# A change to a kernel

A Trainium2 kernel in raw Bass. Each change is traced through the code before it is run; then its result is given, and at the end why.

## The inputs

From the reference program:

~~~python
kernel_name = 'mk_gnn_ffn_d2_gnn_r32_0a91ad'
~~~

The reference program's inputs, by name, type and shape:

~~~text
x: float32 [3125, 256]
src: int32 [50000]
dst: int32 [50000]
edge_type_16: int32 [50000]
L0_gnn_W_self: float32 [3, 256, 256]
L0_gnn_W_neigh: float32 [3, 256, 256]
L0_gnn_bias: float32 [3, 256]
L0_ffn_gamma: float32 [256]
L0_ffn_beta: float32 [256]
L0_ffn_Wr: float32 [256, 8]
L0_ffn_br: float32 [8]
L0_ffn_W1: float32 [8, 256, 512]
L0_ffn_b1: float32 [8, 512]
L0_ffn_W2: float32 [8, 512, 256]
L0_ffn_b2: float32 [8, 256]
L1_gnn_relvectors: float32 [16, 256]
L1_gnn_w_ih: float32 [768, 256]
L1_gnn_w_hh: float32 [768, 256]
L1_gnn_b_ih: float32 [768]
L1_gnn_b_hh: float32 [768]
L1_ffn_gate_w: float32 [256, 16]
L1_ffn_gate_b: float32 [16]
L1_ffn_w1: float32 [16, 256, 512]
L1_ffn_b1: float32 [16, 512]
L1_ffn_w2: float32 [16, 512, 256]
L1_ffn_b2: float32 [16, 256]
L1_ffn_gamma: float32 [256]
L1_ffn_beta: float32 [256]
~~~

## The kernel

This version passes the check below. Parts that the changes do not touch are left out, as marked.

~~~python
from contextlib import ExitStack
import numpy as np
import concourse.bass as bass
from concourse import mybir
F32 = mybir.dt.float32
F16 = mybir.dt.float16
I32 = mybir.dt.int32
ALU = mybir.AluOpType
ACT = mybir.ActivationFunctionType
AX = mybir.AxisListType
P = 128
N_NODES = 3125
D = 256
KD = D // P
# ... lines 15 to 17 left out
NP = NT * P
LAST = N_NODES - (NT - 1) * P
REL_ROW = -(-LAST // 32) * 32
EROWS = 80
ECOLS = N_EDGES // EROWS
BLOCK = 125
KB = ECOLS // BLOCK
# ... lines 25 to 29 left out
BANKS = 3
# ... lines 31 to 39 left out
KH = HID // P
LAYERS = 3
# ... lines 42 to 49 left out
BANK = 512
# ... lines 51 to 76 left out
def at_start(k):
    return isinstance(k, int) and k == 0
def tile_loop(engine, step, n=2, ahead=0, behind=0):
    first = max(1, -(-behind // n))
    whole = (NT - ahead) // n
# ... lines 82 to 92 left out
def rows(t):
    return bass.ds(t * P, P)
def used_rows(t, whole=False):
# ... lines 96 to 104 left out
def build_counts(nc, ins, cst, dr):
    with ExitStack() as ctx:
        sb = lambda n, s, d=F32: ctx.enter_context(nc.sbuf_tensor(n, s, d))
        sem = cst.semaphores.stage("graph_")
        pb = lambda n: ctx.enter_context(nc.psum_tensor(n, [P, BANK], F32))
# ... lines 110 to 125 left out
        first = sb("first", [EROWS, KB])
# ... lines 127 to 142 left out
        ps = [pb(f"ps_counts{i}") for i in range(2 * BANKS)]
# ... lines 144 to 148 left out
        beyond_ready, counted, block_ready, begin_ready = (sem("beyond_ready"), sem("counted"), sem("block_ready"),
                                                           sem("begin_ready"))
# ... lines 151 to 172 left out
        with nc.Block() as block:
            @block.sync
            def _(sp):
# ... lines 176 to 186 left out
                sp.dma_start(dr.x0[N_NODES:NP, :], zeros[0:NP - N_NODES, :]).then_inc(filled, 16)
                sp.wait_ge(filled, 16 * 2)
            @block.gpsimd
            def _(pool):
# ... lines 191 to 230 left out
                nc.gpsimd.memset(cst.counts[:, :, STEPS * WSTEP * WIN:NP], 0.0).then_inc(padded, 1)
            @block.vector
            def _(dve):
# ... lines 234 to 398 left out
                dve.sem_inc(slow_finished, 1)
# ... lines 400 to 408 left out
            def _(pe):
                pe.sem_inc(bank_done, BANKS * 2)
# ... lines 411 to 478 left out
            def _(act):
                act.dma_start(raw[:, 2], ins["edge_type_16"].rearrange("(p e) -> p e", p=EROWS)).then_inc(edge_loaded, 16)
                nc.scalar.preload_act_table(ACT.Copy)
                act.sem_inc(moved, BANKS * 2)
                def step(it, b):
                    for a in range(BANKS):
                        act.wait_ge(bank_done, (it + 2) * BANKS + a + 1)
                        nc.scalar.copy(cst.counts[:, :, bass.ds((it * BANKS + a) * SUB * WIN, SUB * WIN)].rearrange("p s (j n) -> p s j n", j=SUB),
                                       ps[b * BANKS + a][:, 0:SUB * PLACES].rearrange("p (j s n) -> p s j n", j=SUB, n=WIN)).then_inc(moved, 1)
# ... lines 488 to 505 left out
def load_layer(sp, ins, cst, layer):
    for k in range(KD):
        sp.dma_start(cst.layer_weights[:, k, 0:D], ins["L0_gnn_W_self"][layer, rows(k), :]).then_inc(cst.layer_loaded, 16)
        sp.dma_start(cst.layer_weights[:, k, D:2 * D], ins["L0_gnn_W_neigh"][layer, rows(k), :]).then_inc(cst.layer_loaded, 16)
    sp.dma_start(cst.layer_bias, ins["L0_gnn_bias"][layer].partition_broadcast(P)).then_inc(cst.layer_loaded, 16)
def project(nc, ins, cst, dr, layer, source, parts, room, stages, earlier, source_stored):
    norm = layer == 0
    sem = cst.semaphores.stage(f"proj{layer}_")
    weights, bias, w_loaded = cst.layer_weights, cst.layer_bias, cst.layer_loaded
    w_count = 16 * LAYER_LOADS * (layer + 1)
    B = 4
# ... lines 517 to 521 left out
    stored = [sem(f"stored{b}") for b in range(2)]
# ... lines 523 to 530 left out
    def load(sp, t, b, use):
        if source_stored is not None:
            sp.wait_ge(source_stored[b % 2], use * 32 + (b // 2 + 1) * 16)
        sp.dma_start(h[b], source[rows(t), :]).then_inc(h_loaded[b], 16)
    def sync(sp):
        def step(k, b):
            t = k * B + b
            if not past(t + B):
                sp.wait_ge(normed if norm else turned, t + 1)
                if source_stored is not None:
                    sp.sem_inc(row_free, 1)
                load(sp, t + B, b, k + 1)
            sp.wait_ge(own_ready, t + 1)
            sp.dma_start(dr.own[rows(t), :], own[b % 2][:]).then_inc(stored[b % 2], 16)
# ... lines 545 to 597 left out
    def vector(dve):
# ... lines 599 to 604 left out
        def step(k, buf):
# ... lines 606 to 617 left out
            if not early(t - 2):
                dve.wait_ge(stored[b], (k * 2 + buf // 2) * 16)
            nc.vector.tensor_tensor(own[b][:], ps_o[b][:, 0:D], bias, ALU.add).then_inc(own_ready, 1)
        dve.wait_ge(w_loaded, w_count)
        if earlier is not None:
            dve.wait_ge(earlier.lo_ready, NT)
            for b in range(2):
                dve.wait_ge(earlier.stored[b], 16 * uses(b))
# ... lines 626 to 642 left out
    stages.own_ready, stages.lo_ready, stages.stored = own_ready, lo_ready, stored
    return stages
def aggregate(nc, ins, cst, dr, tag, parts, target, room, stages, mine, earlier, following=None, relu=False, residual=None,
              mixture=None, next_layer=None):
    sem = cst.semaphores.stage(tag)
    own, total, out, ps = room.own_in, room.total, room.out, room.ps
    loaded = [sem(f"loaded{b}") for b in range(2)]
    stored = [sem(f"stored{b}") for b in range(2)]
    summed, taken, ready = sem("summed"), sem("taken"), sem("ready")
    if mixture is not None:
        E, router, router_bias, gamma, beta, logit = mixture
        before, inner, xn, xT, stats = room.before, room.inner, room.xn, room.xT, room.stats
        weights, bias, scale, shift = room.router, room.bias, room.scale, room.shift
# ... lines 656 to 663 left out
    def sync(sp):
        def load(t, b):
            sp.dma_start(own[b], dr.own[rows(t), :]).then_inc(loaded[b], 16)
            if residual is not None:
                sp.dma_start(before[b], residual[rows(t), :]).then_inc(loaded[b], 16)
        def store_tokens(u, b):
            sp.wait_ge(normed, u + 1)
            sp.dma_start(dr.tokens[rows(u), :], xn[b][:]).then_inc(tokens_stored[b], 16)
        def step(k, b):
# ... lines 673 to 676 left out
            sp.dma_start(target[rows(t), :], out[b][:]).then_inc(stored[b], 16)
# ... lines 678 to 681 left out
        for b in range(2):
            sp.wait_ge(mine.stored[b], 16)
# ... lines 684 to 686 left out
        if mixture is not None:
            sp.dma_start(weights[:], router.rearrange("(k p) e -> p k e", p=P)).then_inc(w_loaded, 16)
            for to, row in ((bias[:], router_bias), (scale, gamma), (shift, beta)):
                sp.dma_start(to, row.partition_broadcast(P)).then_inc(w_loaded, 16)
        for b in range(2):
            sp.wait_ge(mine.stored[b], 16 * uses(b))
        loop(sp, step)
        if mixture is not None:
            store_tokens(NT - 1, (NT - 1) % 2)
            for b in range(2):
                sp.wait_ge(stored[b], 16 * uses(b))
# ... lines 698 to 754 left out
    def vector(dve):
        def token(u, b, stores):
# ... lines 757 to 765 left out
            nc.vector.tensor_tensor(xn[b][:], inner[b][:], shift, ALU.add).then_inc(normed, 1)
        def keep_logit(u, b):
            dve.wait_ge(scored, u + 1)
            nc.vector.tensor_tensor(tile_of(logit, u), ps_l[b][:, 0:E], bias[:], ALU.add).then_inc(logit_ready, 1)
        def step(k, b):
            t = k * 2 + b
            dve.wait_ge(summed, t + 1)
            if not at_start(k):
                dve.wait_ge(stored[b], k * 16)
# ... lines 775 to 801 left out
        if earlier is not None:
            for b in range(2):
                dve.wait_ge(earlier.stored[b], 16 * uses(b))
        if mixture is not None:
            for b in range(2):
                dve.wait_ge(mine.stored[b], 16 * uses(b))
            dve.sem_inc(logit_ready, 2)
# ... lines 809 to 814 left out
    stages.taken, stages.stored = taken, stored
    return stages
def run_layers(nc, ins, cst, dr, parts, mixture):
    sources, targets = (dr.x0, dr.h1, dr.h2), (dr.h1, dr.h2, dr.x1)
    with ExitStack() as ctx:
        sb = lambda n, s, d=F32: ctx.enter_context(nc.sbuf_tensor("layer_" + n, s, d))
# ... lines 821 to 824 left out
        room.own_in, room.total, room.out = [a[:] for a in pair("own_in", [P, D])], pair("total", [P, D]), pair("out", [P, D])
        room.hn = [a[:] for a in room.total]
        room.before, room.scale, room.shift = cst.layer_rows[0:2], cst.layer_rows[2], cst.layer_rows[3]
        room.inner, room.xn, room.xT = room.rest, room.own, room.hT
        E, odd = mixture[0], cst.layer_rows[4]
        room.stats = [[odd[:, (i * 2 + b) * 10:(i * 2 + b + 1) * 10] for b in range(2)] for i in range(2)]
        room.router, room.bias = odd[:, 40:40 + KD * E].rearrange("p (k e) -> p k e", k=KD), odd[:, 40 + KD * E:40 + (KD + 1) * E]
        room.ps_t, room.ps_n, room.ps_o = bank("ps_t", [P, KD, P]), bank("ps_n", [P, BANK]), bank("ps_o", [P, BANK])
        room.ps = bank("ps", [P, 2 * D])
        projects, sums = [Stages() for _ in range(LAYERS)], [Stages() for _ in range(LAYERS)]
        for layer in range(LAYERS):
            first, last = layer == 0, layer == LAYERS - 1
# ... lines 837 to 869 left out
def tile_ends(nc, engine, plan, experts):
    _, ends = nc.values_load_multi_w_load_instructions(plan.bounds[0:1, experts, 1:2].rearrange("p e c -> p (e c)"),
                                                       engines=[engine.engine], min_val=1, max_val=plan.most)
    return ends
def route(nc, cst, dr, tag, E, logit, plan, expert_weights):
    with ExitStack() as ctx:
        sb = lambda n, s, d=F32: ctx.enter_context(nc.sbuf_tensor(tag + n, s, d))
        sem = cst.semaphores.stage(tag)
        pb = lambda n, s: ctx.enter_context(nc.psum_tensor(tag + n, s, F32))
# ... lines 879 to 886 left out
        chosen = sb("chosen", [P, 2, NT, E])
# ... lines 888 to 892 left out
        ends = sb("ends", [P, E])
# ... lines 894 to 908 left out
        consts, numbered = sem("consts"), sem("numbered")
# ... lines 910 to 912 left out
        with nc.Block(no_gpsimd_drain=True) as block:
# ... lines 914 to 943 left out
            def _(dve):
                dve.wait_ge(consts, 1)
                wide = lambda a: a.unsqueeze(2).to_broadcast([P, NT, E])
                for c in range(2):
# ... lines 948 to 955 left out
                    nc.vector.tensor_tensor(chosen[:, c], key[:], wide(least[:]), ALU.is_equal)
                    dve.drain()
                    if c == 0:
                        nc.vector.scalar_tensor_tensor(logit[:], chosen[:, c], -3e38, logit[:], ALU.mult, ALU.add)
                        dve.drain()
                nc.vector.tensor_tensor(either[:], chosen[:, 0], chosen[:, 1], ALU.add).then_inc(picked, 1)
# ... lines 962 to 973 left out
                dve.drain()
                nc.vector.tensor_tensor_scan(ends[:], ones[:], tiles[:], 0.0, ALU.mult, ALU.add)
                dve.drain()
# ... lines 977 to 982 stand in the diff
                dve.drain()
                nc.vector.scalar_tensor_tensor(upto[:], base[:].unsqueeze(2).to_broadcast([P, E, NT]), float(P), upto[:],
                                               ALU.mult, ALU.add)
# ... lines 986 to 990 left out
                for c in range(2):
                    nc.vector.tensor_tensor(chosen[:, c], slot[:], chosen[:, c], ALU.mult)
                dve.drain()
                nc.vector.tensor_reduce(slot_f[:], chosen[:], AX.X, ALU.add)
# ... lines 995 to 1014 left out
                nc.vector.reciprocal(plan.weight[0][:], least[:])
                dve.drain()
                nc.vector.tensor_tensor(plan.weight[1][:], plan.weight[0][:], ratio[:], ALU.mult)
# ... lines 1018 to 1022 left out
                nc.vector.tensor_scalar(second, ps_token[1][:, 0:MT], 0.0, float(NP), ALU.not_equal, ALU.mult)
# ... lines 1024 to 1034 left out
            def _(pool):
# ... lines 1036 to 1043 left out
                iota(spare_row[:], [[0, 1]], 1, 2 * NP - HALF)
                iota(number[:], [[1, P], [0, NT]], 0).then_inc(numbered, 1)
                pool.wait_ge(token_ready, 1)
                for b in range(2):
                    pool.indirect_dma_start(expert_weights.fetched[:, b, :], None, dr.tokens, bass.IndirectOffsetOnAxis(
                        ap=plan.token[:, b:b + 1], axis=0)).then_inc(expert_weights.fetch_done[b], 16)
def open_experts(ctx, nc, cst, tag, experts, w1, w2, b1, buffers, shelf=()):
    weights = Weights()
    sb = lambda n, s: ctx.enter_context(nc.sbuf_tensor(tag + n, s, F32))
    sem = cst.semaphores.stage(tag)
    homes = list(shelf) + [sb(f"rows{b}", [P, KH * D])[:] for b in range(2 * buffers - len(shelf))]
    weights.up = [homes[2 * b].rearrange("p (k h) -> p k h", k=KD) for b in range(buffers)]
    weights.down = [homes[2 * b + 1].rearrange("p (k d) -> p k d", k=KH) for b in range(buffers)]
    weights.b1, weights.b1_rows, weights.b1_loaded = b1, sb("b1_rows", [experts * KH, P]), sem("b1_loaded")
    weights.fetched, weights.fetch_done = sb("fetched", [P, 2, D]), [sem(f"fetch_done{b}") for b in range(2)]
# ... lines 1059 to 1061 left out
def load_expert(sp, weights, e, b):
    sp.dma_start(weights.up[b], weights.w1[bass.ds(e, 1)].rearrange("a (k p) h -> p (a k) h", p=P)).then_inc(
        weights.loaded[b], 16)
    sp.dma_start(weights.down[b], weights.w2[bass.ds(e, 1)].rearrange("a (k p) d -> p (a k) d", p=P)).then_inc(
        weights.loaded[b], 16)
def run_experts(nc, cst, dr, tag, weights, b2, function, plan):
    with ExitStack() as ctx:
        sb = lambda n, s, d=F32: ctx.enter_context(nc.sbuf_tensor(tag + n, s, d))
        sem = cst.semaphores.stage(tag)
        pb = lambda n, s: ctx.enter_context(nc.psum_tensor(tag + n, s, F32))
        E, B = weights.experts, weights.buffers
        up, down, w_loaded = weights.up, weights.down, weights.loaded
# ... lines 1074 to 1076 left out
        fetched, fetch_done = weights.fetched, weights.fetch_done
        x, x_ready = sb("x", [P, D]), sem("x_ready")
        index_ready, fetch_begun, fetch_ready = sem("index_ready"), sem("fetch_begun"), sem("fetch_ready")
        index, row = (sb(n, [P, 2], I32) for n in ("index", "row"))
# ... lines 1081 to 1083 left out
        ps_x, ps_y, ps_b = pb("ps_x", [P, KD, P]), pb("ps_y", [P, BANK]), pb("ps_b", [P, BANK])
        ps_h = [pb(f"ps_h{c}", [P, BANK]) for c in range(KH)]
        b1_turned, b2_loaded = sem("b1_turned"), sem("b2_loaded")
        x_turned, xT_ready = sem("x_turned"), sem("xT_ready")
        h_ready, hT_ready, y_product, y_ready = sem("h_ready"), sem("hT_ready"), sem("y_product"), sem("y_ready")
        y_stored, y_free = sem("y_stored"), sem("y_free")
        row_ready, store_begun = sem("row_ready"), sem("store_begun")
        most = max_tiles(E)
        def expert_loop(step, ends):
            for e in range(E):
                step(e, e // B, e % B, ends[e - 1] if e > 0 else 0, ends[e])
        with nc.Block(no_gpsimd_drain=True) as block:
            @block.sync
            def _(sp):
                sp.dma_start(b2_all[:], b2.partition_broadcast(P)).then_inc(b2_loaded, 16)
                for e in range(E - B):
                    sp.wait_ge(y_ready, plan.ends_sp[e] + 1)
# ... lines 1101 to 1107 stand in the diff
                    pool.sem_inc(fetch_ready, 1)
                    pool.wait_ge(index_ready, k * 2 + (b + 1))
                    pool.wait_ge(x_ready, k * 2 + (b + 1))
# ... lines 1111 to 1123 stand in the diff
                for b in range(2):
# ... lines 1125 to 1140 stand in the diff
                nc.tensor.transpose(ps_b[:, 0:E * KH], b1_rows[:], cst.ident[0:E * KH, 0:E * KH]).then_inc(b1_turned, 1)
                def turn(q):
                    pe.wait_ge(x_ready, q + 1)
# ... lines 1144 to 1147 left out
                def step(e, k, b, start, end):
                    with pe.Fori(start, end) as q:
# ... lines 1150 to 1157 left out
                        pe.wait_ge(y_ready, q + 1)
# ... lines 1159 to 1166 left out
            def _(act):
# ... lines 1168 to 1171 left out
                def step(e, k, b, start, end):
                    with act.Fori(start, end) as q:
                        for c in range(KH):
                            act.wait_ge(h_ready, q * KH + (c + 1))
                            nc.scalar.activation(hT[:, c, :], ps_h[c][:, 0:P], function,
                                                 bias=b1_col[:, bass.ds(e * KH + c, 1)]).then_inc(hT_ready, 1)
                        act.wait_ge(fetch_ready, q + 3)
                        act.wait_ge(x_turned, q + 2)
                        nc.scalar.copy(x[:], fetched[:, bass.ds(q % 2, 1), :].rearrange("p a d -> p (a d)")).then_inc(
                            x_ready, 1)
                expert_loop(step, plan.ends_act)
            @block.vector
            def _(dve):
                dve.sem_inc(y_ready, 1)
                nc.vector.tensor_copy(index[:], plan.token[:, 2:4]).then_inc(index_ready, 2)
                dve.wait_ge(fetch_ready, 1)
                nc.vector.tensor_copy(x[:], fetched[:, 0, :]).then_inc(x_ready, 1)
                dve.wait_ge(x_turned, 1)
                nc.vector.tensor_copy(xT[:], ps_x[:]).then_inc(xT_ready, 1)
                dve.wait_ge(fetch_ready, 2)
                nc.vector.tensor_copy(x[:], fetched[:, 1, :]).then_inc(x_ready, 1)
                dve.wait_ge(b2_loaded, 16)
                def step(e, k, b, start, end):
                    with dve.Fori(start, end) as q:
                        dve.wait_ge(x_turned, q + 2)
                        nc.vector.tensor_copy(xT[:], ps_x[:]).then_inc(xT_ready, 1)
                        dve.wait_ge(fetch_ready, q + 3)
                        nc.vector.tensor_copy(index[:, bass.ds(q % 2, 1)], plan.token[:, bass.ds(q + 4, 1)]).then_inc(index_ready, 1)
                        dve.wait_ge(y_product, q + 1)
                        dve.wait_ge(y_free, q + 1)
                        nc.vector.tensor_copy(row[:, bass.ds(q % 2, 1)], plan.row[:, bass.ds(q, 1)]).then_inc(row_ready, 1)
                        nc.vector.tensor_tensor(y[:, bass.ds(q % 2, 1), :].rearrange("p a d -> p (a d)"), ps_y[:, 0:D],
                                                b2_all[:, bass.ds(e, 1), :].rearrange("p a d -> p (a d)"),
                                                ALU.add).then_inc(y_ready, 1)
                end = 0
# ... lines 1207 to 1219 stand in the diff
    with ExitStack() as ctx:
        tag = "relate_"
        sb = lambda n, s, d=F32: ctx.enter_context(nc.sbuf_tensor(tag + n, s, d))
# ... lines 1223 to 1229 stand in the diff
        vectors = sb("vectors", [P, D])
        ps = [ctx.enter_context(nc.psum_tensor(tag + f"ps{b}", [P, 2 * D], F32)) for b in range(HEAD)]
        got = [sem(f"got{b}") for b in range(B)]
        stored, hn_stored, red_stored = ([sem(f"{n}{b}") for b in range(2)] for n in ("stored", "hn_stored", "red_stored"))
# ... lines 1234 to 1236 left out
        v_loaded, cleared, v_hi_ready, v_rest_ready, rels_ready = (sem("v_loaded"), sem("cleared"), sem("v_hi_ready"),
# ... lines 1238 to 1241 left out
        def sums_loop(engine, step):
            for t in range(HEAD + 2):
                step(t, t // 2, t % 2, t if t < HEAD else t % 2)
            with engine.Fori(HEAD // 2 + 1, NT // 2) as k:
                for b in range(2):
                    step(k * 2 + b, k, b, b)
            step(NT - 1, NT // 2, 0, 0)
        with nc.Block() as block:
            @block.sync
# ... lines 1251 to 1267 stand in the diff
                    sp.wait_ge(red_ready, t + 1)
# ... lines 1269 to 1275 stand in the diff
                sums_loop(sp, store_sums)
                for b in range(2):
                    sp.wait_ge(stored[b], 16 * uses(b))
                    sp.wait_ge(hn_stored[b], 16 * uses(b))
# ... lines 1280 to 1285 stand in the diff
                def source(s):
                    for d in range(HEAD):
                        last = nc.tensor.matmul(ps[d][:], cst.counts[:, bass.ds(s, 1), d * P:(d + 1) * P].rearrange("p a d -> p (a d)"),
                                                tile_of(parts, s), start=at_start(s), stop=isinstance(s, int) and s == NT - 1)
                        if isinstance(s, int) and s == NT - 1:
# ... lines 1291 to 1293 left out
                with pe.Fori(1, NT - 1) as s:
# ... lines 1295 to 1299 left out
                def step(t, k, b, bank):
                    if isinstance(t, int) and t < HEAD:
                        return
                    pe.wait_ge(red_ready, t - HEAD + 1 if isinstance(t, int) and t < HEAD + 2 else t - 1)
                    for s in range(NT):
                        last = nc.tensor.matmul(ps[bank][:], cst.counts[:, s, bass.ds(t * P, P)], parts[:, s, :],
# ... lines 1306 to 1309 left out
            def _(act):
# ... lines 1311 to 1334 left out
                act.wait_ge(v_loaded, 16)
                nc.scalar.copy(parts[rels, NT - 1, 0:D], vectors[rels, :]).then_inc(v_hi_ready, 1)
                act.wait_ge(v_rest_ready, 1)
                nc.scalar.activation(parts[rels, NT - 1, D:2 * D], rest[0][rels, :], ACT.Copy,
                                     scale=LO_SCALE).then_inc(rels_ready, 1)
            @block.vector
            def _(dve):
# ... lines 1342 to 1353 left out
                    nc.vector.tensor_tensor(rest[b][:], hn[b][:], tile_of(parts, u)[:, 0:D], ALU.subtract).then_inc(rest_ready, 1)
                def step(k, b):
                    t = k * B + b
# ... lines 1357 to 1371 stand in the diff
                        norm_of(t - 1, before_use, before_d)
                    dve.wait_ge(taken, t + 1)
                    nc.vector.bn_stats(small[d][:, 0:6], out[d][:])
# ... lines 1375 to 1388 left out
                dve.wait_ge(v_loaded, 16)
                nc.vector.tensor_tensor(rest[0][rels, :], vectors[rels, :], parts[rels, NT - 1, 0:D],
                                        ALU.subtract).then_inc(v_rest_ready, 1)
                def keep_sums(t, k, b, bank):
                    dve.wait_ge(summed, t + 1)
                    if early(t - 2):
                        dve.wait_ge(stored[b], 16 * uses(b))
                    else:
                        dve.wait_ge(red_stored[b], k * 16)
                    nc.vector.tensor_copy(mixed[b][:], ps[bank][:, 0:D])
                    dve.drain()
                    nc.vector.scalar_tensor_tensor(out[b][:], ps[bank][:, D:2 * D], 1.0 / LO_SCALE, mixed[b][:], ALU.mult,
# ... lines 1401 to 1403 left out
def combine(nc, cst, dr, tag, plan, tokens, base, gamma, output):
    with ExitStack() as ctx:
        sb = lambda n, s, d=F32: ctx.enter_context(nc.sbuf_tensor(tag + n, s, d))
# ... lines 1407 to 1413 stand in the diff
        ps = [ctx.enter_context(nc.psum_tensor(tag + f"ps{b}", [P, BANK], F32)) for b in range(B)]
        got = [sem(f"got{b}") for b in range(B)]
        stored = [sem(f"stored{b}") for b in range(2)]
        weights_ready, mixed, var_ready, std_ready = sem("weights_ready"), sem("mixed"), sem("var_ready"), sem("std_ready")
        inverted, centred, ready = sem("inverted"), sem("centred"), sem("ready")
        loop = lambda engine, step: tile_loop(engine, step, n=B, ahead=2, behind=B)
        buffer = lambda k, b: (k * 2 + b // 2, b % 2)
        with nc.Block() as block:
# ... lines 1422 to 1429 stand in the diff
                    if not past(t + B):
                        load(t + B, b)
                    if not early(t - 1):
                        store(t - 1, b - 1)
                def store(u, b):
                    sp.wait_ge(ready, u + 1)
                    if past(u + 1):
                        sp.dma_start(output[u * P:N_NODES, :], out[b % 2][0:LAST, :]).then_inc(stored[b % 2], 16)
                    else:
                        sp.dma_start(output[rows(u), :], out[b % 2][:]).then_inc(stored[b % 2], 16)
                for b in range(B):
                    load(b, b)
                    if b == 0:
                        sp.dma_start(scale[:], gamma.partition_broadcast(P)).then_inc(w_loaded, 16)
                tile_loop(sp, step, n=B, ahead=B, behind=2)
                store(NT - 1, NT - 1)
                for b in range(2):
                    sp.wait_ge(stored[b], 16 * uses(b))
            @block.tensor
# ... lines 1449 to 1460 stand in the diff
            def _(act):
                nc.scalar.preload_act_table(ACT.Sqrt)
                def spread_weights(t, b):
                    if not early(t - 2):
                        act.wait_ge(mixed, t - 1)
                    nc.scalar.activation(weigh[0][b][:], cst.ident[:], ACT.Copy, scale=plan.weight[0][:, bass.ds(t, 1)])
                    nc.scalar.activation(weigh[1][b][:], cst.ident[:], ACT.Copy,
                                         scale=plan.weight[1][:, bass.ds(t, 1)]).then_inc(weights_ready, 1)
# ... lines 1469 to 1478 left out
            def _(dve):
# ... lines 1480 to 1482 left out
                def norm_of(u, b):
                    nc.vector.scalar_tensor_tensor(normal[b % 2][:], ps[b][:, 0:D], small[b % 2][:, 6:7], scale[:], ALU.subtract,
                                                   ALU.mult).then_inc(centred, 1)
                def last_of(u, use, d):
                    dve.wait_ge(centred, u + 1)
                    dve.wait_ge(inverted, u + 1)
                    if not early(u - 2):
                        dve.wait_ge(stored[d], use * 16)
                    nc.vector.scalar_tensor_tensor(out[d][:], normal[d][:], small[d][:, 9:10], tile_of(base, u), ALU.mult,
                                                   ALU.add).then_inc(ready, 1)
                def step(k, b):
# ... lines 1494 to 1497 left out
                    dve.wait_ge(mixed, t + 1)
                    nc.vector.bn_stats(small[d][:, 0:6], ps[b][:, 0:D])
# ... lines 1500 to 1513 left out
def load_gru_rows(sp, ins, cst, w_rows):
    for i, n in enumerate(("L1_gnn_w_ih", "L1_gnn_w_hh")):
        sp.dma_start(w_rows[:, i], ins[n].rearrange("(g p) d -> p g d", p=P)).then_inc(cst.gru_rows_loaded, 16)
def gru(nc, ins, cst, dr, w_rows, sums, states, source, result, stats, E, router, router_bias, beta, tokens, logit):
    G = 3 * D
    GC = G // P
    with ExitStack() as ctx:
        sb = lambda n, s, d=F32: ctx.enter_context(nc.sbuf_tensor("gru_" + n, s, d))
        sem = cst.semaphores.stage("gru_")
        pb = lambda n, s: ctx.enter_context(nc.psum_tensor("gru_" + n, s, F32))
        B = 4
        wT = sb("wT", [P, 2, KD, G])
        bias = sb("bias", [P, 2, G])
        both = sb("both", [P, 2 * D])
        x = [[sb(f"x{b}_{i}", [P, D]) for i in range(2)] for b in range(B)]
        before = [sb(f"before{b}", [P, D]) for b in range(B)]
# ... lines 1530 to 1539 left out
        ps_t = [pb(f"ps_t{b}", [P, 2, KD, P]) for b in range(2)]
        ps_g = [pb(f"ps_g{b}", [P, 2 * D]) for b in range(2)]
        ps_n = [pb(f"ps_n{b}", [P, 2, D]) for b in range(2)]
        b_loaded, w_turned = sem("b_loaded"), sem("w_turned")
# ... lines 1544 to 1553 left out
        s_weights, s_bias, shift = sb("router", [P, KD, E]), sb("router_bias", [P, E]), sb("shift", [P, D])
        dev, inv = sb("dev", [P, NT]), sb("inv", [P, NT])
        scoreT = [sb(f"scoreT{b}", [P, KD, P]) for b in range(2)]
        ps_s, ps_l = pb("ps_s", [P, 2, KD, P]), pb("ps_l", [P, NT, E])
        turned_home = lambda u: ps_s[:, u % 2] if u < TAIL else ps_t[u % 2][:, 0]
        r_loaded, shift_loaded, kept, stored = sem("r_loaded"), sem("shift_loaded"), sem("kept"), sem("stored")
        measured, dev_ready, inv_ready = sem("measured"), sem("dev_ready"), sem("inv_ready")
        s_turned, sT_ready, scored = sem("s_turned"), sem("sT_ready"), sem("scored")
        parts_of = [slice(0, PART_A), slice(PART_A, PART_B), slice(PART_B, NT)]
# ... lines 1563 to 1570 stand in the diff
                        sp.wait_ge(used, t - (B - 1))
# ... lines 1572 to 1580 stand in the diff
                    sp.dma_start(dr.tokens[rows(u), :], tile_of(tokens, u)).then_inc(stored, 16)
                sp.wait_ge(stored, 16 * NT)
            @block.tensor
            def _(pe):
                pe.wait_ge(cst.gru_rows_loaded, 32)
                for n in range(2 * GC):
# ... lines 1587 to 1589 left out
                    for c in range(KD):
                        last = nc.tensor.transpose(w_banks[n % len(w_banks)][:, c * P:(c + 1) * P],
                                                   w_rows[:, i, g, c * P:(c + 1) * P], cst.ident[:])
# ... lines 1593 to 1601 left out
                def step(k, b):
# ... lines 1603 to 1606 left out
                    if not (at_start(k) and b < 2):
# ... lines 1608 to 1617 left out
                def turn_token(u, copied):
                    pe.wait_ge(kept, u + 1)
                    if copied > 0:
                        pe.wait_ge(sT_ready, copied)
                    for c in range(KD):
# ... lines 1623 to 1628 stand in the diff
                                                start=c == 0, stop=c == KD - 1, skip_group_check=True)
                    last.then_inc(scored, 1)
                def score_some(t):
                    for u in TURNED_AT.get(t - 1, ()):
                        score(u)
                    together = TURNED_AT.get(t, ())
# ... lines 1635 to 1641 stand in the diff
                        score_some(k * B + b)
                loop(pe, step_and_score)
                score_some(NT)
# ... lines 1645 to 1650 left out
            def _(act):
# ... lines 1652 to 1658 left out
                def deviation(i):
                    act.wait_ge(measured, i + 1)
                    nc.scalar.activation(dev[:, parts_of[i]], stats[:, parts_of[i], 1], ACT.Sqrt, bias=cst.eps[:]).then_inc(
# ... lines 1662 to 1667 left out
                def step(k, b):
                    t, d = k * B + b, b % 2
                    if not past(t + 1):
                        if not (at_start(k) and b == 0):
                            act.wait_ge(product, t)
                        copy_turned(t + 1, 1 - d)
                    if isinstance(t, int):
# ... lines 1675 to 1698 left out
            def _(dve):
# ... lines 1700 to 1702 left out
                dve.wait_ge(b_loaded, 32)
                nc.vector.tensor_tensor(both[:], bias[:, 0, 0:2 * D], bias[:, 1, 0:2 * D], ALU.add)
# ... lines 1705 to 1717 left out
                def step(k, b):
# ... lines 1719 to 1721 left out
                    nc.vector.tensor_tensor(hidden[d][:], ps_n[d][:, 1, :], bias[:, 1, 2 * D:G], ALU.add)
                    nc.vector.tensor_tensor(cand[d][:], ps_n[d][:, 0, :], bias[:, 0, 2 * D:G], ALU.add)
                    dve.drain()
                    dve.sem_inc(pre_ready, 1)
                    if not (at_start(k) and b == 0):
# ... lines 1727 to 1735 left out
                    if not isinstance(t, int):
                        return
                    for i, after in enumerate((PART_A, PART_B)):
                        if t == after:
                            dve.drain()
                            dve.sem_inc(measured, 1)
# ... lines 1742 to 1756 left out
                dve.sem_inc(measured, 1)
# ... lines 1758 to 1762 left out
                dve.wait_ge(r_loaded, 32)
                dve.wait_ge(scored, NT)
                nc.vector.tensor_tensor(logit[:], ps_l[:], s_bias[:].unsqueeze(1).to_broadcast([P, NT, E]), ALU.add)
            @block.gpsimd
            def _(pool):
                pool.wait_ge(shift_loaded, 16)
                for u in range(NT):
                    pool.wait_ge(kept, u + 1)
                    nc.gpsimd.tensor_tensor(tile_of(result, u), tile_of(result, u), shift[:], ALU.add)
def four_blocks(nc, ins, out):
    scratch = lambda n, r, c=D: nc.dram_tensor(n, [r, c], F32, kind="Internal").ap()
    dr = Scratch()
    dr.x0, dr.x1, dr.x2 = (scratch(f"x{i}", NP) for i in range(3))
    dr.h1, dr.h2 = scratch("h1", NP), scratch("h2", NP)
# ... lines 1777 to 1782 stand in the diff
        cst.semaphores = Semaphores(nc)
        cst.ident, cst.ones, cst.before = sb("ident", [P, P]), sb("ones", [P, P]), sb("before", [P, P])
        cst.eps = sb("eps", [P, 1])
        w_rows = sb("gru_rows", [P, 2, 3 * KD, D])
        with ExitStack() as graph:
            gb = lambda n, s, d=F32: graph.enter_context(nc.sbuf_tensor(n, s, d))
            cst.counts = gb("counts", [P, NT, NP], F16)
# ... lines 1790 to 1792 left out
            if True:
                cst.layer_weights = w_rows[:, 0, 0:2 * KD, :].rearrange("p (k c) d -> p k (c d)", k=KD)
                cst.layer_bias = w_rows[:, 0, 2 * KD, :]
                cst.layer_rows = [w_rows[:, 1, i, :] for i in range(3 * KD)]
# ... lines 1797 to 1799 left out
                with nc.sbuf_tensor("parts", [P, NT, 2 * D], F16) as parts:
                    run_layers(nc, ins, cst, dr, parts, (E0, ins["L0_ffn_Wr"], ins["L0_ffn_br"], ins["L0_ffn_gamma"],
                                                         ins["L0_ffn_beta"], logit0))
            def plan_for(stack, tag, experts):
                pb = lambda n, s, d=F32: stack.enter_context(nc.sbuf_tensor(tag + n, s, d))
# ... lines 1805 to 1810 stand in the diff
            with ExitStack() as mix:
                plan = plan_for(mix, "mix0_", E0)
                cst.semaphores.clear()
                with ExitStack() as matrices:
                    weights = open_experts(matrices, nc, cst, "experts0_", E0, ins["L0_ffn_W1"], ins["L0_ffn_W2"],
                                           ins["L0_ffn_b1"], 2, shelf=[
                                               w_rows[:].rearrange("p i c d -> p (i c d)")[:, i * KH * D:(i + 1) * KH * D]
# ... lines 1818 to 1821 left out
                with nc.sbuf_tensor("parts_rel", [P, NT, 2 * D], F16) as parts:
                    relate(nc, ins, cst, dr, plan, parts, w_rows)
        E1 = ins["L1_ffn_gate_w"].shape[1]
        x3, stats3 = sb("x3", [P, NT, D]), sb("x3_stats", [P, NT, 2])
        with ExitStack() as mix:
# ... lines 1827 to 1829 left out
            gru(nc, ins, cst, dr, w_rows, dr.red, dr.hn, dr.x2, x3, stats3, E1, ins["L1_ffn_gate_w"], ins["L1_ffn_gate_b"],
# ... lines 1831 to 1842 left out
    arrays, ins = {}, {}
# ... lines 1844 to 1846 left out
        ins[name] = nc.dram_tensor(f"in_{name}", a.shape, mybir.dt.from_np(a.dtype), kind="ExternalInput").ap()
# ... lines 1848 to 1851 left out
~~~

## The check

Each version is built for the chip and then run in the instruction-level simulator with its race detector on. The run must end, and the outputs must be finite and agree with the reference within bounds. A version can fail by a data race, a semaphore race, a deadlock, NaN or inf, wrong values, a read of memory that it has not written, or a refusal by the build. The simulator fills memory that was never written with NaN and refuses most reads of bytes that still belong to an earlier tile. The race detector takes semaphore waits and drains, with what follows from them, as order. Queue order serves between TensorE's matmuls and transposes, except in the row-tile case below; on another engine it does not order a compute instruction's write after an earlier compute instruction's read, whatever the distance. It also counts as data races, when nothing orders them, two engines on one PSUM bank and 32-partition quadrant, reads included; two matmuls from different row tiles of one tiling mode into one bank and quadrant; and two Pool instructions in which different Q7 cores both read or both write the same 16 partitions, the cores being counted from each operand's start partition. A wait on an engine's compute instruction covers its earlier compute instructions. Most reads of SBUF or PSUM bytes last written under another tensor's name are refused, padding included.

## Change 1, to the kernel above

~~~diff
--- before.py
+++ after.py
@@ -977,6 +977,7 @@
                 nc.vector.tensor_copy(plan.bounds[:, :, 1], ends[0:1, :])
                 nc.vector.tensor_tensor(base[:], ends[:], tiles[:], ALU.subtract)
                 dve.drain()
+                nc.vector.tensor_scalar(plan.last_tile[:], ends[0:1, E - 1:E], -1.0, None, ALU.add)
                 nc.vector.tensor_copy(plan.bounds[:, :, 0], base[0:1, :]).then_inc(bounds_ready, 1)
                 nc.vector.tensor_tensor(upto[:].rearrange("p e t -> p (e t)"), upto[:].rearrange("p e t -> p (e t)"),
                                         ps_sum[:, 0:NT * E], ALU.subtract)
@@ -1101,7 +1102,7 @@
                     load_expert(sp, weights, e + B, e % B)
             @block.gpsimd
             def _(pool):
-                total = pool.value_load(plan.bounds[0:1, E - 1, 1:2], min_val=1, max_val=most)
+                last_tile = pool.value_load(plan.last_tile[:], min_val=E - 1, max_val=most)
                 pool.sem_inc(y_free, 2)
                 def fetch(k, b):
                     pool.wait_ge(fetch_done[b], k * 16 + 16)
@@ -1111,13 +1112,14 @@
                     pool.sem_inc(fetch_begun, 1)
                     pool.indirect_dma_start(fetched[:, b, :], None, dr.tokens, bass.IndirectOffsetOnAxis(
                         ap=index[:, b:b + 1], axis=0)).then_inc(fetch_done[b], 16)
-                def store(k, b):
-                    first = isinstance(k, int) and k == 0 and b == 0
-                    if not first:
+                def store(k, b, free_one=True):
+                    if free_one:
                         pool.wait_ge(y_stored, k * 32 + b * 16)
                         pool.sem_inc(y_free, 1)
                     pool.wait_ge(row_ready, k * 2 + (b + 1))
                     pool.wait_ge(y_ready, k * 2 + (b + 2))
+                    store_one(b)
+                def store_one(b):
                     pool.sem_inc(store_begun, 1)
                     pool.indirect_dma_start(dr.chosen, bass.IndirectOffsetOnAxis(ap=row[:, b:b + 1], axis=0), y[:, b, :],
                                             None).then_inc(y_stored, 16)
@@ -1125,16 +1127,22 @@
                     fetch(0, b)
                 for b in range(2):
                     fetch(1, b)
-                    store(0, b)
-                pairs = nc.s_assert_within((total + 1) // 2 + 1, 3, most // 2 + 2,
-                                           skip_runtime_bounds_check_because="an expert has a tile")
-                with pool.Fori(2, pairs) as k:
+                    store(0, b, free_one=b > 0)
+                last = nc.s_assert_within(last_tile // 2, (E - 1) // 2, most // 2,
+                                          skip_runtime_bounds_check_because="an expert has a tile")
+                with pool.Fori(2, last + 1) as k:
                     for b in range(2):
                         fetch(k, b)
                         store(k - 1, b)
-                pool.wait_ge(y_stored, pairs * 32 - 32)
                 for b in range(2):
-                    pool.wait_ge(fetch_done[b], pairs * 16 + 16)
+                    pool.wait_ge(fetch_done[b], last * 16 + 32)
+                    pool.sem_inc(fetch_ready, 1)
+                    pool.wait_ge(y_stored, last * 32 + b * 16)
+                    pool.sem_inc(y_free, 1)
+                    pool.wait_ge(row_ready, last * 2 + (b + 1))
+                    pool.wait_ge(y_ready, last * 2 + (b + 2))
+                    store_one(b)
+                pool.wait_ge(y_stored, last * 32 + 32)
             @block.tensor
             def _(pe):
                 pe.wait_ge(b1_loaded, 16)
@@ -1207,13 +1215,9 @@
                 for e in range(E):
                     begin, (end,) = end, tile_ends(nc, dve, plan, slice(e, e + 1))
                     step(e, e // B, e % B, begin, end)
-                total = dve.value_load(plan.bounds[0:1, E - 1, 1:2], min_val=1, max_val=most)
-                dve.wait_ge(store_begun, total + 0)
+                dve.drain()
                 dve.sem_inc(row_ready, 1)
                 dve.sem_inc(y_ready, 1)
-                dve.wait_ge(fetch_begun, total + 2)
-                dve.sem_inc(index_ready, 1)
-                dve.sem_inc(x_ready, 1)
 def relate(nc, ins, cst, dr, plan, parts, w_rows):
     rels = slice(REL_ROW, REL_ROW + N_REL)
     HEAD = 8
@@ -1223,7 +1227,7 @@
         pair = lambda n, s, d=F32: [sb(f"{n}{b}", s, d) for b in range(2)]
         sem = cst.semaphores.stage(tag)
         B = 4
-        y = [[w_rows[:, c, b, :] for c in range(2)] for b in range(B)]
+        y = [w_rows[:, 0:2, b, :] for b in range(B)]
         x = [w_rows[:, b // 2, B + b % 2, :] for b in range(B)]
         mixed, out, small = pair("mixed", [P, D]), pair("out", [P, D]), pair("small", [P, 10])
         hn, rest = pair("hn", [P, D]), pair("rest", [P, D])
@@ -1251,17 +1255,16 @@
             def _(sp):
                 def load(t, b):
                     sp.dma_start(x[b], dr.x1[rows(t), :]).then_inc(got[b], 16)
-                    for c in range(2):
-                        sp.dma_start(y[b][c], dr.chosen[bass.ds(c * NP + t * P, P), :]).then_inc(got[b], 16)
+                    sp.dma_start(y[b], dr.both_choices[rows(t)]).then_inc(got[b], 16)
                 def store_normed(u, b):
                     sp.wait_ge(normed, u + 1)
                     sp.dma_start(dr.hn[rows(u), :], hn[b % 2][:]).then_inc(hn_stored[b % 2], 16)
                 def step(k, b):
                     t = k * B + b
                     sp.wait_ge(taken, t + 1)
+                    sp.dma_start(dr.x2[rows(t), :], out[b % 2][:]).then_inc(stored[b % 2], 16)
                     if not past(t + B):
                         load(t + B, b)
-                    sp.dma_start(dr.x2[rows(t), :], out[b % 2][:]).then_inc(stored[b % 2], 16)
                     if not early(t - 1):
                         store_normed(t - 1, b + 1)
                 def store_sums(t, k, b, bank):
@@ -1269,7 +1272,6 @@
                     sp.dma_start(dr.red[rows(t), :], out[b][:]).then_inc(red_stored[b], 16)
                 for b in range(B):
                     load(b, b)
-                sp.dma_start(vectors[rels, :], ins["L1_gnn_relvectors"]).then_inc(v_loaded, 16)
                 tile_loop(sp, step, n=B, ahead=B, behind=2)
                 store_normed(NT - 1, NT - 1)
                 load_gru_rows(sp, ins, cst, w_rows)
@@ -1280,6 +1282,7 @@
                     sp.wait_ge(red_stored[b], 16 * uses(b))
             @block.gpsimd
             def _(pool):
+                pool.dma_start(vectors[rels, :], ins["L1_gnn_relvectors"]).then_inc(v_loaded, 16)
                 nc.gpsimd.memset(parts[REL_ROW:P, NT - 1, :], 0.0).then_inc(cleared, 1)
             @block.tensor
             def _(pe):
@@ -1357,15 +1360,15 @@
                     use, d = buffer(k, b)
                     behind = not early(t - 1)
                     before_use, before_d = buffer(k, b - 1) if b > 0 else buffer(k - 1, B - 1)
-                    dve.wait_ge(got[b], k * 48 + 48)
-                    nc.vector.scalar_tensor_tensor(mixed[d][:], y[b][0], plan.weight[0][:, bass.ds(t, 1)], x[b],
+                    dve.wait_ge(got[b], k * 32 + 32)
+                    nc.vector.scalar_tensor_tensor(mixed[d][:], y[b][:, 0, :], plan.weight[0][:, bass.ds(t, 1)], x[b],
                                                    ALU.mult, ALU.add).then_inc(begun, 1)
                     if behind:
                         inverse_of(t - 1, before_d)
                     if not early(t - 2):
                         dve.wait_ge(stored[d], use * 16)
                     dve.wait_ge(begun, t + 1)
-                    nc.vector.scalar_tensor_tensor(out[d][:], y[b][1], plan.weight[1][:, bass.ds(t, 1)], mixed[d][:],
+                    nc.vector.scalar_tensor_tensor(out[d][:], y[b][:, 1, :], plan.weight[1][:, bass.ds(t, 1)], mixed[d][:],
                                                    ALU.mult, ALU.add).then_inc(taken, 1)
                     if behind:
                         dve.wait_ge(inverted, t)
@@ -1407,7 +1410,7 @@
         pair = lambda n, s, d=F32: [sb(f"{n}{b}", s, d) for b in range(2)]
         sem = cst.semaphores.stage(tag)
         B = 4
-        y = [[sb(f"y{b}_{c}", [P, D]) for c in range(2)] for b in range(B)]
+        y = [sb(f"y{b}", [P, 2, D]) for b in range(B)]
         weigh = [pair(f"weigh{c}_", [P, P]) for c in range(2)]
         out, small, normal = pair("out", [P, D]), pair("small", [P, 10]), pair("normal", [P, D])
         scale, w_loaded = sb("gamma", [P, D]), sem("w_loaded")
@@ -1422,8 +1425,7 @@
             @block.sync
             def _(sp):
                 def load(t, b):
-                    for c in range(2):
-                        sp.dma_start(y[b][c][:], dr.chosen[bass.ds(c * NP + t * P, P), :]).then_inc(got[b], 16)
+                    sp.dma_start(y[b][:], dr.both_choices[rows(t)]).then_inc(got[b], 16)
                 def step(k, b):
                     t = k * B + b
                     sp.wait_ge(mixed, t + 1)
@@ -1449,12 +1451,12 @@
             def _(pe):
                 def step(k, b):
                     t = k * B + b
-                    pe.wait_ge(got[b], k * 32 + 32)
+                    pe.wait_ge(got[b], k * 16 + 16)
                     pe.wait_ge(weights_ready, t + 1)
                     if not early(t - B):
                         pe.wait_ge(centred, t - (B - 1))
                     for c in range(2):
-                        nc.tensor.matmul(ps[b][:, 0:D], weigh[c][b % 2][:], y[b][c][:], start=c == 0, stop=False)
+                        nc.tensor.matmul(ps[b][:, 0:D], weigh[c][b % 2][:], y[b][:, c, :], start=c == 0, stop=False)
                     nc.tensor.matmul(ps[b][:, 0:D], cst.ident[:], tile_of(tokens, t), start=False, stop=True).then_inc(mixed, 1)
                 loop(pe, step)
             @block.scalar
@@ -1563,8 +1565,10 @@
         with nc.Block() as block:
             @block.sync
             def _(sp):
-                for i, n in enumerate(("L1_gnn_b_ih", "L1_gnn_b_hh")):
-                    sp.dma_start(bias[:, i], ins[n].partition_broadcast(P)).then_inc(b_loaded, 16)
+                def load_router():
+                    sp.dma_start(s_weights[:], router.rearrange("(k p) e -> p k e", p=P)).then_inc(r_loaded, 16)
+                    sp.dma_start(s_bias[:], router_bias.partition_broadcast(P)).then_inc(r_loaded, 16)
+                    sp.dma_start(shift[:], beta.partition_broadcast(P)).then_inc(shift_loaded, 16)
                 def step(k, b):
                     t = k * B + b
                     if not at_start(k):
@@ -1572,9 +1576,11 @@
                     sp.dma_start(x[b][0][:], sums[rows(t), :]).then_inc(loaded[b], 16)
                     sp.dma_start(x[b][1][:], states[rows(t), :]).then_inc(loaded[b], 16)
                     sp.dma_start(before[b][:], source[rows(t), :]).then_inc(loaded[b], 16)
-                sp.dma_start(s_weights[:], router.rearrange("(k p) e -> p k e", p=P)).then_inc(r_loaded, 16)
-                sp.dma_start(s_bias[:], router_bias.partition_broadcast(P)).then_inc(r_loaded, 16)
-                sp.dma_start(shift[:], beta.partition_broadcast(P)).then_inc(shift_loaded, 16)
+                    if at_start(k) and b == 0:
+                        for i, n in enumerate(("L1_gnn_b_ih", "L1_gnn_b_hh")):
+                            sp.dma_start(bias[:, i], ins[n].partition_broadcast(P)).then_inc(b_loaded, 16)
+                    if at_start(k) and b == B - 1:
+                        load_router()
                 loop(sp, step)
                 for u in range(NT):
                     sp.wait_ge(kept, u + 1)
@@ -1623,6 +1629,8 @@
                         last = nc.tensor.transpose(turned_home(u)[:, c, :], tokens[:, u, c * P:(c + 1) * P], cst.ident[:])
                     last.then_inc(s_turned, 1)
                 def score(u):
+                    if u == 0:
+                        pe.wait_ge(r_loaded, 32)
                     pe.wait_ge(sT_ready, u + 1)
                     for c in range(KD):
                         last = nc.tensor.matmul(ps_l[:, u, :], scoreT[u % 2][:, c, :], s_weights[:, c, :],
@@ -1635,7 +1643,6 @@
                     for u in together:
                         turn_token(u, together[0])
                 turn(0, 1)
-                pe.wait_ge(r_loaded, 32)
                 def step_and_score(k, b):
                     step(k, b)
                     if isinstance(k, int):
@@ -1777,6 +1784,7 @@
     dr.own, dr.hn, dr.red = scratch("own", NP), scratch("hn", NP), scratch("red", NP)
     dr.packed = nc.dram_tensor("packed", [N_EDGES + 2 * P, 1], I32, kind="Internal").ap()
     dr.tokens, dr.chosen = scratch("tokens", NP), scratch("chosen", 2 * NP + P)
+    dr.both_choices = dr.chosen[0:2 * NP, :].rearrange("(c n) d -> n c d", c=2)
     with ExitStack() as ctx:
         sb = lambda n, s, d=F32: ctx.enter_context(nc.sbuf_tensor(n, s, d))
         cst = Resident()
@@ -1805,6 +1813,7 @@
                 plan = Plan()
                 plan.weight = [pb(f"weight{c}", [P, NT]) for c in range(2)]
                 plan.bounds = pb("bounds", [1, experts, 2], I32)
+                plan.last_tile = pb("last_tile", [1, 1], I32)
                 plan.most = max_tiles(experts)
                 plan.token, plan.row = (pb(n, [P, max_tiles(experts) + 6], I32) for n in ("token", "row"))
                 return plan
~~~

### Trace

1. Hunks in order.
- `route`: new DVE write of `plan.last_tile` = `ends[E-1] - 1`, placed before the copy that raises `bounds_ready`.
- `run_experts`, Pool: `total` is replaced by `last_tile`; `store` is split; the loop ends at `last + 1`; a new two-trip tail touches `fetch_ready`, `y_stored`, `y_free`, `row_ready`, `y_ready`.
- `run_experts`, DVE tail: the waits on `store_begun` and `fetch_begun` and the extra `index_ready` and `x_ready` increments go; a drain precedes the `row_ready` and `y_ready` increments.
- `relate`: `y[b]` becomes one view; one DMA from `dr.both_choices`; the `x2` store moves before `load`; the `vectors` DMA moves to Pool; `got` counts 32 per trip.
- `combine`: `y[b]` is `[P, 2, D]`, one DMA, `got` counts 16.
- `gru`: bias and router loads move into `step`; the `r_loaded` wait moves into `score(0)`.
- `four_blocks`: `dr.both_choices` and `plan.last_tile` are declared.

2. `last_tile` in `route`. Its input `ends` is written by the scan, and two `dve.drain()` calls lie between. The output is int32 in SBUF, like `plan.bounds`. The next DVE instruction carries `then_inc(bounds_ready, 1)`, and a wait on an engine's compute instruction covers its earlier compute instructions. The next instruction reads `base`, not `last_tile`. Pool's `value_load` sits in the later block of `run_experts`, where `plan.bounds` was read; the waiters on `bounds_ready` are left out. `value_load` takes `E - 1` as the minimum and the assert takes `(E - 1) // 2`, which hold if each expert has a tile; the lines that compute `tiles` are left out.

3. Semaphore totals, with T tiles and q = 0..T-1.
- `index_ready`: 2 + T.
- `x_ready`: 2 from DVE plus T from ACT = T + 2.
- `row_ready`: T, plus the tail's 1.
- `y_ready`: 1 + T, plus the tail's 1.
- `last` = (T-1)//2. Pool runs `fetch(k, b)` for k = 0..`last` and `store` for tiles 0..2·`last`-1; the tail stores tiles 2·`last` and 2·`last`+1.

4. Do the fetch waits stay reachable without the removed increments? The last fetch, `fetch(last, 1)`, waits for `index_ready` and `x_ready` ≥ 2·`last`+2.
- T = 10: `last` = 4, wait 10, available 12.
- T = 9: `last` = 4, wait 10, available 11.
Both are met by the regular increments.

5. Does `fetch_ready` reach what DVE and ACT need? They wait for `q + 3`, at most T + 2. The fetches give 2·`last`+2 and the tail gives 2 more, which is 12 for both T = 10 and T = 9. The needs are 12 and 11. `fetch_done[b]` holds 16 from `route` plus 16·(`last`+1), which equals `last * 16 + 32`, the tail's wait.

6. Tail order for T = 10, `last` = 4.
- b = 0: `fetch_ready` becomes 11. Wait `y_stored` ≥ 128, met by the 8 stores issued. `y_free`: 2 + 7 from the stores of tiles 1..7, + 1 = 10. `row_ready` ≥ 9 and `y_ready` ≥ 10 need tile q = 8, whose DVE and ACT trips need `fetch_ready` ≥ 11, just given. PE's inner waits are partly left out; the printed one, `x_ready` ≥ q + 1, is met.
- b = 1: `fetch_ready` becomes 12, `y_stored` ≥ 144. Tile 9 needs `fetch_ready` ≥ 12 and `y_free` ≥ 10, both given. `row_ready` ≥ 10 and `y_ready` ≥ 11 follow. The final wait is 160 = 10 stores.
No cycle appears among the printed waits.

7. Do different increments meet those waits for even T? Take the tail at b = 1, T = 10: `pool.wait_ge(row_ready, 10)`. `row_ready` reaches 10 by the copy for q = 9. The extra `dve.sem_inc(row_ready, 1)` is sequencer-side, but `dve.drain()` precedes it, so it follows every DVE engine increment and is number 11. Likewise `y_ready` ≥ 11 is met by tile 9's add, and the extra increment is number 12. The count order is fixed by the drain. SP's `y_ready` waits stop at expert E-B-1, and PE waits for at most T, so both lie below the extra increment.

8. Odd T = 9, tail b = 1: the waits are `row_ready` ≥ 10 and `y_ready` ≥ 11, met only by the post-drain increments. `store_one(1)` then scatters `y[:, 1, :]` with `row[:, 1]`, both still holding tile 7. Could this collide with tile 7's first store into the same `dr.chosen` rows? The line `pool.wait_ge(y_stored, last * 32 + b * 16)` asks for 144, all 9 earlier stores. The bytes are identical, and DVE writes nothing after the drain.

9. Is `y_stored` shared by two DMAs in flight? The Trainium skill's page "DMA: Bandwidth & Descriptors" warns that a shared semaphore can fill early. Store j waits for 16·j, every store before it, so only one store is in flight. The freed slot is safe too: DVE at q waits `y_free` ≥ q + 1, raised at store q-1 after `y_stored` ≥ 16(q-1), which covers tile q-2.

10. Fetches left unconsumed: every `fetch_done` count is waited in the tail. ACT's last read of `fetched` follows `fetch_ready`, and no later fetch overwrites it. In the loop, `fetch(k, b)` waits `x_ready` ≥ 2k+b+1 before it overwrites slot b.

11. `relate`. `y[b]` = `w_rows[:, 0:2, b, :]` covers index b in 0..3 of the third axis, of size 3·KD = 6. `x[b]` uses indices 4 and 5, so they are disjoint. The SBUF side keeps partitions in dim 0. `both_choices[rows(t)]` gives rows c·NP + t·P + p, the rows that the two old DMAs read, at most 2·NP-1. Two DMAs per load give 32, matching `k * 32 + 32`; the wait asks for the full count issued. Both `load(t + B, b)` and the `x2` store follow `sp.wait_ge(taken, t + 1)`, which covers DVE's reads of `y[b]` and `x[b]`.

12. The `vectors` DMA on Pool increments `v_loaded` by 16, and ACT and DVE both wait `v_loaded` ≥ 16 before they read. The neighbouring memset writes `parts`, a different tensor. The semaphore has this single DMA.

13. `combine`. One DMA per load gives 16, matching `k * 16 + 16`. Reload follows `sp.wait_ge(mixed, t + 1)`, raised by the last matmul of the group. The space is the same, 2·D floats per buffer.

14. `gru`. `at_start(k)` is true only for the integer 0. The wait at the top of `step` is skipped `if not at_start(k)`, so the bias loads at b = 0 and `load_router()` at b = 3 issue without any wait. `first = max(1, ...)` in `tile_loop` points to a peeled first trip; its body is left out. `b_loaded` ≥ 32 and `r_loaded` ≥ 32 are full counts. `s_weights` is first read in `score`: u = 0 waits itself, and `score(u)` waits `sT_ready` ≥ u + 1, which fits ascending u. `TURNED_AT` is left out. DVE keeps its own `r_loaded` wait, and Pool keeps `shift_loaded`.

15. Weighing. No printed line shows a fault. The counts close for even and odd T. The riskiest new access is the repeated scatter for odd T, closed by `pool.wait_ge(y_stored, last * 32 + b * 16)` and the `dve.drain()` before the extra increments. The remaining risk is the detector's view of those two increments, which for even T no wait consumes, and then the ordering of the `last_tile` load. The forecast is a pass.

Verdict before the run: it passes the check (chance of passing: 70 in 100).

### Result

The version passed the check. It also gave the right result on a Trainium2 chip.

## Why change 1 passed

A near version failed with a data race:

~~~text
RaceCondition: Single-core race (core 0)
WRITE(chosen) without proper synchronization with prior op WRITE(chosen) that updates experts1_y_stored to 976, but this WRITE only waited on experts1_y_stored >= 960 since its last clear or decrement (55 increments before that are not counted). Both are SDMA packets (numbered per (queue, engine) ring, over the whole run, in the order their producers registered them): prior is packet #245 on SWDGE queue 0 (qPoolDynamic) engine 15; current is packet #246 on SWDGE queue 0 (qPoolDynamic) engine 15: same ring (engine 15), but no packet from #245 up to (not including) #246 carries DMB or WB, and a  [cut]
[cut]
~~~

From that version to this one:

~~~diff
--- before.py
+++ after.py
@@ -1138,7 +1138,6 @@
                     pool.wait_ge(fetch_done[b], last * 16 + 32)
                     pool.sem_inc(fetch_ready, 1)
-                    if b == 0:
-                        pool.wait_ge(y_stored, last * 32)
-                        pool.sem_inc(y_free, 1)
+                    pool.wait_ge(y_stored, last * 32 + b * 16)
+                    pool.sem_inc(y_free, 1)
                     pool.wait_ge(row_ready, last * 2 + (b + 1))
                     pool.wait_ge(y_ready, last * 2 + (b + 2))
~~~

The weak point is the new two-trip tail on Pool, which issues two indirect scatters into `dr.chosen` one after the other. Each is preceded by `pool.wait_ge(y_stored, last * 32 + b * 16)`, the full count of all earlier stores, so one scatter is in flight at a time, as in `store`.

The near version kept that wait under `if b == 0`, at `last * 32`. Its message fits `last` = 30: the prior write raises `experts1_y_stored` to 976 = 960 + 16, so it is the tail's b = 0 store. The later write had waited only for 960, so it is likely the b = 1 store. The passing line asks for 976 there.

The message does not name the shared rows. They are likely the spare rows: `dr.chosen` has `2 * NP + P` rows and `route` fills `spare_row`, but the lines that build `plan.row` are left out.

The rule comes from the message and from the Trainium skill's page "DMA: Bandwidth & Descriptors", which agree. Two DMAs on the same queue and engine are not ordered in their writes; a wait on the first one's full completion count orders them. The near version on a chip: not run.

The trace in hindsight. No step's conclusion was found false, but two sentences are wrong as worded. Step 14 has a guard backwards: the `used` wait runs `if not at_start(k)` and is skipped only at k = 0. Step 6 calls `x_ready` the one printed PE wait, but `pe.wait_ge(y_ready, q + 1)` is printed too; it is met by the first increment and the q earlier tiles. Steps 8 and 9 decided it: the tail wait covers "all 9 earlier stores", and one store is in flight.

Steps 8 and 15 quoted the right line for a different pair. For T = 9, the repeat of tile 7 is already covered by the b = 0 wait of 128. The `b * 16` term orders the b = 1 store after the b = 0 store, the pair that the near version's counts point to; rows shared between different tiles were not considered.

Steps 2, 6 and 14 rested on left-out lines. The pass settles, for these inputs, the doubts on the post-drain increments and the `last_tile` load.

To carry over. When the last trips of a loop of indirect scatters are peeled into a tail, check that each peeled store still waits for the full completion count of the store before it. Scatters of different tiles into one DRAM tensor may share rows, and the same queue does not order their writes.
